# Peeling the first trip of ScalarE's message-tile loop and of VectorE's aggregation loop, with guards on waits whose threshold is zero

A Trainium2 kernel in raw Bass, reviewed for correctness before it was run.

## The reference

~~~python
import numpy as np
import jax
import jax.numpy as jnp
def _softmax(x, axis=-1):
    return jax.nn.softmax(x, axis=axis)
def _gelu(x):
    return jax.nn.gelu(x, approximate=True)
def _silu(x):
    return jax.nn.silu(x)
def _sigmoid(x):
    return jax.nn.sigmoid(x)
def _layernorm(x, axis=-1, eps=1e-05):
    m = jnp.mean(x, axis=axis, keepdims=True)
    v = jnp.var(x, axis=axis, keepdims=True)
    return (x - m) / jnp.sqrt(v + eps)
def _scatter_add(tgt, idx, src, axis=0):
    return tgt.at[idx].add(src)
def _segment_sum(src, seg, n):
    return jax.ops.segment_sum(src, seg, n)
kernel_name = 'mk_gnn_preln_d1_gnn_r8_615f7c'
def setup_inputs(seed: int=0):
    np.random.seed(seed)
    _w = jnp.asarray
    def _rec_inputs():
        import jax
        import jax.numpy as jnp
        _gk = jax.random.key(seed)
        x = -0.0001126 + 1 * jax.random.normal(jax.random.fold_in(_gk, 1), (1250, 768), jnp.float32)
        src = jax.random.randint(jax.random.fold_in(_gk, 2), (20000,), 0, 1250, jnp.int32)
        dst = jnp.minimum((1250 * jax.random.uniform(jax.random.fold_in(_gk, 3), (20000,)) ** 2.0).astype(jnp.int32), 9999)
        _o = jnp.argsort(dst, stable=True)
        src = src[_o]
        dst = dst[_o]
        edge_type_34 = jax.random.randint(jax.random.fold_in(_gk, 12), (20000,), 0, 34, jnp.int32)
        return (x, src, dst, edge_type_34)
    x, src, dst, edge_type_34 = _rec_inputs()
    def _L0_gnn_setup():
        import jax, jax.numpy as jnp
        import numpy as np
        N_NODES = 1250
        N_EDGES = 12500
        N_REL = 34
        DIM = 768
        def _graph_encoder(x, edge_index, edge_type, W_rel, W_root, b_rgcn, W_gcn, b_gcn):
            n = x.shape[0]
            src, dst = (edge_index[0], edge_index[1])
            ones = jnp.ones((src.shape[0],), dtype=x.dtype)
            seg = edge_type * n + dst
            agg = jax.ops.segment_sum(x[src], seg, num_segments=N_REL * n)
            cnt = jax.ops.segment_sum(ones, seg, num_segments=N_REL * n)
            mean = agg.reshape(N_REL, n, -1) / jnp.maximum(cnt, 1.0).reshape(N_REL, n, 1)
            h1 = jnp.einsum('rni,rio->no', mean, W_rel) + x @ W_root + b_rgcn
            xw = h1 @ W_gcn
            deg = jax.ops.segment_sum(ones, dst, num_segments=n) + 1.0
            dinv = jax.lax.rsqrt(deg)
            norm = dinv[src] * dinv[dst]
            out = jax.ops.segment_sum(xw[src] * norm[:, None], dst, num_segments=n)
            out = out + xw * (dinv * dinv)[:, None]
            return out + b_gcn
        key = jax.random.key(seed)
        ks = jax.random.split(key, 6)
        scale = 1.0 / np.sqrt(DIM)
        x = jax.random.normal(ks[0], (N_NODES, DIM), dtype=jnp.float32)
        edge_index = jax.random.randint(ks[1], (2, N_EDGES), 0, N_NODES, dtype=jnp.int32)
        edge_type = jax.random.randint(ks[2], (N_EDGES,), 0, N_REL, dtype=jnp.int32)
        W_rel = jax.random.normal(ks[3], (N_REL, DIM, DIM), dtype=jnp.float32) * scale
        W_root = jax.random.normal(ks[4], (DIM, DIM), dtype=jnp.float32) * scale
        b_rgcn = jnp.zeros((DIM,), dtype=jnp.float32)
        W_gcn = jax.random.normal(ks[5], (DIM, DIM), dtype=jnp.float32) * scale
        b_gcn = jnp.zeros((DIM,), dtype=jnp.float32)
        return {'x': x, 'edge_index': edge_index, 'edge_type': edge_type, 'W_rel': W_rel, 'W_root': W_root, 'b_rgcn': b_rgcn, 'W_gcn': W_gcn, 'b_gcn': b_gcn}
    _L0_gnn_all = _L0_gnn_setup()
    _L0_gnn_in = {k: v for k, v in _L0_gnn_all.items() if k in ('W_rel', 'W_root', 'b_rgcn', 'W_gcn', 'b_gcn')}
    del _L0_gnn_all
    return {'x': x, 'src': src, 'dst': dst, 'edge_type_34': edge_type_34, 'L0_gnn_W_rel': _L0_gnn_in['W_rel'], 'L0_gnn_W_root': _L0_gnn_in['W_root'], 'L0_gnn_b_rgcn': _L0_gnn_in['b_rgcn'], 'L0_gnn_W_gcn': _L0_gnn_in['W_gcn'], 'L0_gnn_b_gcn': _L0_gnn_in['b_gcn']}
def reference(x, src, dst, edge_type_34, L0_gnn_W_rel, L0_gnn_W_root, L0_gnn_b_rgcn, L0_gnn_W_gcn, L0_gnn_b_gcn):
    import jax
    import jax.numpy as jnp
    def _L0_gnn_ref(x, edge_index, edge_type, W_rel, W_root, b_rgcn, W_gcn, b_gcn):
        import jax, jax.numpy as jnp
        import numpy as np
        N_NODES = 1250
        N_EDGES = 12500
        N_REL = 34
        DIM = 768
        def _graph_encoder(x, edge_index, edge_type, W_rel, W_root, b_rgcn, W_gcn, b_gcn):
            n = x.shape[0]
            src, dst = (edge_index[0], edge_index[1])
            ones = jnp.ones((src.shape[0],), dtype=x.dtype)
            seg = edge_type * n + dst
            agg = jax.ops.segment_sum(x[src], seg, num_segments=N_REL * n)
            cnt = jax.ops.segment_sum(ones, seg, num_segments=N_REL * n)
            mean = agg.reshape(N_REL, n, -1) / jnp.maximum(cnt, 1.0).reshape(N_REL, n, 1)
            h1 = jnp.einsum('rni,rio->no', mean, W_rel) + x @ W_root + b_rgcn
            xw = h1 @ W_gcn
            deg = jax.ops.segment_sum(ones, dst, num_segments=n) + 1.0
            dinv = jax.lax.rsqrt(deg)
            norm = dinv[src] * dinv[dst]
            out = jax.ops.segment_sum(xw[src] * norm[:, None], dst, num_segments=n)
            out = out + xw * (dinv * dinv)[:, None]
            return out + b_gcn
        return _graph_encoder(x, edge_index, edge_type, W_rel, W_root, b_rgcn, W_gcn, b_gcn)
    edge_index = jnp.stack([src, dst])
    h = jnp.maximum(_layernorm(x, axis=-1), 0.0)
    x = x + _L0_gnn_ref(h, edge_index, edge_type_34, L0_gnn_W_rel, L0_gnn_W_root, L0_gnn_b_rgcn, L0_gnn_W_gcn, L0_gnn_b_gcn)
    return x
_drawn_inputs = setup_inputs
def setup_inputs(seed=0):
    import zlib
    import numpy as np
    out = dict(_drawn_inputs(seed))
    spreads = {'L0_gnn_b_rgcn': (0.0, 0.1), 'L0_gnn_b_gcn': (0.0, 0.1)}
    factors = {}
    for name, (base, spread) in spreads.items():
        noise = np.random.default_rng([zlib.crc32(name.encode()), seed]).standard_normal(out[name].shape)
        drawn = base * np.exp(spread * noise) if base else spread * noise
        out[name] = jnp.asarray(drawn.astype(out[name].dtype))
    for name, factor in factors.items():
        out[name] = (out[name] * factor).astype(out[name].dtype)
    return out
~~~

## The kernel before

This version passed the check below.

~~~python
import concourse.bass as bass
from concourse import mybir
from contextlib import ExitStack
def relational_gnn_kernel(
    nc: bass.Bass,
    x: bass.AP,
    src: bass.AP,
    dst: bass.AP,
    edge_type: bass.AP,
    W_rel: bass.AP,
    W_root: bass.AP,
    b_rgcn: bass.AP,
    W_gcn: bass.AP,
    b_gcn: bass.AP,
    out: bass.AP,
):
    f32, f32r, f16, i32 = mybir.dt.float32, mybir.dt.float32r, mybir.dt.float16, mybir.dt.int32
    ALU = mybir.AluOpType
    ACT = mybir.ActivationFunctionType
    AX = mybir.AxisListType
    P = 128
    N, D = x.shape
    E = src.shape[0]
    R = W_rel.shape[0]
    ND, NB = 125, 10
    EP, ET = 125, 160
    assert ND * NB == N and EP * ET == E
    KC = D // P
    HALF = D // 2
    BANK = 512
    G = R + NB
    MSG_TILES = (E + R * P) // P
    U = 6
    AGG_TILES = -(-((E + NB * (P - 1)) // P) // U) * U
    TW = 192
    assert MSG_TILES % 2 == 0 and max(MSG_TILES, AGG_TILES) < TW
    LAYERS = R + 2
    WN = KC * D
    EPS = 1e-5
    REL, FIRST, WSLOT, BLK = range(4)
    h_dram = nc.dram_tensor("h_rows", (N, D), f32, kind="Internal").ap()
    msg_dram = nc.dram_tensor("message_rows", (MSG_TILES * P, D), f32, kind="Internal").ap()
    inv_dram = nc.dram_tensor("inverse_counts", (N * R, 1), f32, kind="Internal").ap()
    xw_dram = nc.dram_tensor("xw_rows", (N, D), f32, kind="Internal").ap()
    def nodes(ap):
        return ap.rearrange("(b d) f -> d b f", b=NB)
    def weights(ap):
        return ap.rearrange("(c p) n -> p c n", c=KC)
    with ExitStack() as ctx:
        def sb(name, shape, dt):
            return ctx.enter_context(nc.sbuf_tensor(name, shape, dt))
        def sem(name):
            return ctx.enter_context(nc.semaphore(name))
        ring_at = -(-nc.sbuf_base // 32) * 32
        sb("ring_memory", [P, 4 * WN], f32)
        at = [ring_at, ring_at + 8 * WN]
        def placed(slot, name, shape, dt, size):
            here = at[slot]
            at[slot] += -(-size // 32) * 32
            assert at[slot] <= ring_at + (slot + 1) * 8 * WN
            return nc.alloc_sbuf_tensor_at(name, shape, dt, offset=here)
        wr = nc.alloc_sbuf_tensor_at("w_ring", [P, 2, 2, KC, D], f32r, offset=ring_at)
        wraw = sb("w_raw", [P, KC, D], f32)
        rows6 = wraw
        xt = sb("x_nodes", [ND, NB, D], f32)
        acc = sb("acc", [ND, NB, D], f32)
        rows = [sb(f"h_gathered{u}", [P, D], f32) for u in range(2)]
        ahi = [sb(f"a_hi{u}", [P, KC, P], f32r) for u in range(2)]
        alo = [sb(f"a_lo{u}", [P, KC, P], f32r) for u in range(2)]
        ysb = [sb(f"y_out{u}", [P, D], f32) for u in range(2)]
        idx_src = sb("idx_src", [P, TW], i32)
        idx_cell = sb("idx_cell", [P, TW], i32)
        idx_msg = sb("idx_msg", [P, TW], i32)
        idx_xw = sb("idx_xw", [P, TW], i32)
        dloc = sb("dst_local", [P, TW], f32)
        ctrl = sb("ctrl", [1, 4, TW], i32)
        dinv = sb("dinv", [ND, NB], f32)
        ident = sb("identity", [P, P], f32)
        iota_i = sb("iota_i", [P, R * NB], i32)
        iota_f = sb("iota_f", [P, TW], f32)
        iota_h = sb("iota_h", [P, R * NB], f16)
        part_i = sb("part_i", [P, 1], i32)
        part_f = sb("part_f", [P, 1], f32)
        idxbuf = [sb(f"idxbuf{u}", [P, 1], i32) for u in range(U)]
        cellbuf = [sb(f"cellbuf{u}", [P, 1], i32) for u in range(2)]
        invbuf = [sb(f"invbuf{u}", [P, 1], f32) for u in range(2)]
        selector = [sb(f"selector{u}", [P, P], f32) for u in range(2)]
        psT = [ctx.enter_context(nc.psum_tensor(f"psT{u}", [P, 2 * BANK], f32)) for u in range(2)]
        psY = [ctx.enter_context(nc.psum_tensor(f"psY{u}", [P, 2 * BANK], f32)) for u in range(2)]
        def tview(u, m):
            return psT[u][:, 0:D].rearrange("p (c m) -> p c m", c=KC)[:, :, 0:m]
        def yview(u, m):
            return psY[u][0:m, :].rearrange("p (h n) -> p h n", h=2)[:, :, 0:HALF]
        def halves(ap):
            return ap.rearrange("p (h n) -> p h n", h=2)
        s_edges, s_x, s_bias = sem("edges_loaded"), sem("x_loaded"), sem("bias_loaded")
        s_iota = sem("iota_made")
        s_dve = sem("vector_step")
        s_stats, s_std, s_norm = sem("stats_ready"), sem("std_ready"), sem("norm_ready")
        s_h, s_hst = sem("h_ready"), sem("h_stored")
        s_wload, s_whi, s_wlo = sem("w_loaded"), sem("w_hi_ready"), sem("w_lo_ready")
        s_dT, s_dhi, s_dlo = sem("dense_transposed"), sem("dense_hi"), sem("dense_lo")
        s_dprod, s_dev = sem("dense_product"), sem("dense_evacuated")
        s_sm_in, s_sm = sem("small_operand"), sem("small_product")
        s_hot, s_tab = sem("onehots_ready"), sem("onehots_used")
        s_inv, s_invst = sem("inverse_ready"), sem("inverse_stored")
        s_deg, s_sdeg = sem("degree_ready"), sem("sqrt_degree_ready")
        s_tables = sem("tables_ready")
        s_pidx, s_pidx_m = sem("pool_index_copied"), sem("pool_index_copied_msg")
        s_xb = sem("x_plus_bias")
        s_rows = [sem(f"rows_gathered{u}") for u in range(2)]
        s_invg = [sem(f"inverse_gathered{u}") for u in range(2)]
        s_T, s_hi, s_lo = sem("tile_transposed"), sem("tile_hi"), sem("tile_lo")
        s_prod, s_evac = sem("tile_product"), sem("tile_evacuated")
        s_yst = [sem(f"messages_stored{u}") for u in range(2)]
        s_g6 = [[sem(f"agg{ph}_gathered{u}") for u in range(U)] for ph in range(2)]
        s_ai = [sem(f"agg{ph}_index") for ph in range(2)]
        s_sel = [sem(f"agg{ph}_selector") for ph in range(2)]
        s_ap = [sem(f"agg{ph}_product") for ph in range(2)]
        s_aa = [sem(f"agg{ph}_added") for ph in range(2)]
        s_h1 = sem("h1_complete")
        s_passed = sem("waits_passed")
        s_xw, s_xwst = sem("xw_ready"), sem("xw_stored")
        s_fin, s_out = sem("out_ready"), sem("out_stored")
        prep = ctx.enter_context(ExitStack())
        def tmp(name, shape, dt):
            return prep.enter_context(nc.sbuf_tensor(name, shape, dt))
        edges_i = placed(1, "edges_i", [EP, 3, ET], i32, 12 * ET)
        hot = placed(1, "group_onehot", [EP, G, ET], f32, 4 * G * ET)
        src_f, dst_f, rel_f, blk_f, dp1_f, cell_f = (
            placed(1, name, [EP, ET], f32, 4 * ET) for name in ("src_f", "dst_f", "rel_f", "blk_f", "dp1_f", "cell_f"))
        scan = placed(0, "group_scan", [EP, G * ET], f32, 4 * G * ET)
        pos_f = tmp("pos_f", [EP, 2, ET], f32)
        pos_i = tmp("pos_i", [EP, 2, ET], i32)
        lo_i = pos_f[:, :, :].bitcast(i32)
        lo_f = tmp("lo_f", [EP, 2, ET], f32)
        hi_f = tmp("hi_f", [EP, 2, ET], f32)
        tot = tmp("totals", [EP, G], f32)
        tots = tmp("totals_scan", [EP, G], f32)
        delta = tmp("delta", [EP, G], f32)
        savec = tmp("first_column", [EP, G], f32)
        tri = tmp("tri", [P, P], f32)
        ones = tmp("ones", [P, P], f32)
        c128 = tmp("c128", [P, P], f32)
        mcol = tmp("mask_columns", [P, 8], f32)
        masks = tmp("masks", [G, 3, P], f32)
        ncol = tmp("group_sizes", [G, 4], f32)
        ncol_i = tmp("group_sizes_i", [G, 2], i32)
        tri_t = tmp("tri_tiles", [G, G], f32)
        cmpt = tmp("starts_compared", [G, 2, TW], f32)
        rel_t = tmp("rel_of_tile", [P, TW], f32)
        stats = tmp("bn_stats", [ND, 2, 6], f32)
        mv = tmp("mean_var", [ND, NB, 2], f32)
        nrm = tmp("norm", [ND, 3, NB], f32)
        brow = tmp("b_rgcn_rows", [ND, D], f32)
        bgcn = tmp("b_gcn_rows", [ND, D], f32)
        oh_lo1 = [placed(0, f"oh_lo1{u}", [EP, P], f16, 2 * P) for u in range(2)]
        oh_m1 = [placed(0, f"oh_m1{u}", [EP, 2, MSG_TILES], f16, 4 * MSG_TILES) for u in range(2)]
        oh_lo2 = [placed(0, f"oh_lo2{u}", [EP, P], f16, 2 * P) for u in range(2)]
        oh_m2 = [placed(0, f"oh_m2{u}", [EP, 4, AGG_TILES], f16, 8 * AGG_TILES) for u in range(2)]
        oh_d = [placed(0, f"oh_d{u}", [EP, P], f16, 2 * P) for u in range(2)]
        oh_c = [placed(0, f"oh_c{u}", [EP, NB * R], f16, 2 * NB * R) for u in range(2)]
        cnt = tmp("cell_counts", [ND, NB, R], f32)
        inv = tmp("inverse", [ND, NB, R], f32)
        deg = tmp("degree", [ND, 2, NB], f32)
        block = ctx.enter_context(nc.Block())
        def static_view(t):
            return t[:, :, :].rearrange("p c n -> p (c n)")
        @block.sync
        def _(sp):
            for n, a in enumerate((src, dst, edge_type)):
                sp.dma_start(edges_i[:, n, :], a.rearrange("(p t) -> p t", p=EP)).then_inc(s_edges, 16)
            sp.dma_start(xt[:, :, :], nodes(x)).then_inc(s_x, 16)
            sp.dma_start(wraw[:, :, :], weights(W_root)).then_inc(s_wload, 16)
            sp.dma_start(brow[:, :], b_rgcn.partition_broadcast(ND)).then_inc(s_bias, 16)
            sp.dma_start(bgcn[:, :], b_gcn.partition_broadcast(ND)).then_inc(s_bias, 16)
            sp.wait_ge(s_h, NB)
            sp.dma_start(nodes(h_dram), acc[:, :, :]).then_inc(s_hst, 16)
            with sp.Fori(0, R) as r:
                sp.wait_ge(s_wlo, r + 1)
                sp.wait_ge(s_whi, r + 1)
                sp.dma_start(wraw[:, :, :],
                             W_rel[bass.ds(r, 1), :, :].rearrange("o (c p) n -> p (o c) n", c=KC)
                             ).then_inc(s_wload, 16)
            sp.wait_ge(s_wlo, R + 1)
            sp.wait_ge(s_whi, R + 1)
            sp.dma_start(wraw[:, :, :], weights(W_gcn)).then_inc(s_wload, 16)
            sp.wait_ge(s_xw, NB)
            sp.dma_start(nodes(xw_dram), acc[:, :, :]).then_inc(s_xwst, 16)
            for b in range(NB):
                sp.wait_ge(s_fin, b + 1)
                sp.dma_start(out[b * ND:(b + 1) * ND, :], xt[:, b, :]).then_inc(s_out, 16)
            sp.wait_ge(s_out, 16 * NB)
        @block.gpsimd
        def _(pool):
            nc.gpsimd.iota(iota_i[:, :], [[1, R * NB]], base=0, channel_multiplier=0).then_inc(s_iota, 1)
            nc.gpsimd.iota(part_i[:, :], [[0, 1]], base=0, channel_multiplier=1).then_inc(s_iota, 1)
            pool.wait_ge(s_bias, 32)
            pool.wait_ge(s_h, NB)
            for b in range(NB):
                nc.gpsimd.tensor_tensor(xt[:, b, :], xt[:, b, :], bgcn[:, :], ALU.add).then_inc(s_xb, 1)
            pool.wait_ge(s_tables, 1)
            pool.wait_ge(s_hst, 16)
            pool.wait_ge(s_invst, 16)
            def gather_message_operands(t, u):
                nc.gpsimd.tensor_copy(idxbuf[u][:, :], idx_src[:, bass.ds(t, 1)])
                nc.gpsimd.tensor_copy(cellbuf[u][:, :], idx_cell[:, bass.ds(t, 1)]).then_inc(s_pidx_m, 1)
                pool.wait_ge(s_pidx_m, t + 1)
                pool.sem_inc(s_passed)
                nc.gpsimd.indirect_dma_start(
                    rows[u][:, :], None, h_dram,
                    bass.IndirectOffsetOnAxis(idxbuf[u][:, 0:1], 0)).then_inc(s_rows[u], 16)
                nc.gpsimd.indirect_dma_start(
                    invbuf[u][:, :], None, inv_dram,
                    bass.IndirectOffsetOnAxis(cellbuf[u][:, 0:1], 0)).then_inc(s_invg[u], 16)
            for t in range(2):
                gather_message_operands(t, t)
            with pool.Fori(1, MSG_TILES // 2) as j:
                for u in range(2):
                    pool.wait_ge(s_T, 2 * j + (u - 1))
                    pool.wait_ge(s_evac, 2 * j + (u - 1))
                    gather_message_operands(2 * j + u, u)
            def gather_rows(ph, w, u, index, table):
                nc.gpsimd.tensor_copy(idxbuf[u][:, :], index[:, bass.ds(w, 1)]).then_inc(s_ai[ph], 1)
                pool.wait_ge(s_ai[ph], w + 1)
                pool.sem_inc(s_passed)
                nc.gpsimd.indirect_dma_start(
                    rows6[:, u, :], None, table,
                    bass.IndirectOffsetOnAxis(idxbuf[u][:, 0:1], 0)).then_inc(s_g6[ph][u], 16)
            for ph, index, table in ((0, idx_msg, msg_dram), (1, idx_xw, xw_dram)):
                if ph == 0:
                    for u in range(2):
                        pool.wait_ge(s_yst[u], 16 * (MSG_TILES // 2))
                    pool.wait_ge(s_whi, LAYERS)
                    pool.wait_ge(s_wlo, LAYERS)
                else:
                    pool.wait_ge(s_xwst, 16)
                for u in range(U):
                    gather_rows(ph, u, u, index, table)
                with pool.Fori(1, AGG_TILES // U) as j:
                    for u in range(U):
                        pool.wait_ge(s_ap[ph], U * j + (u - U + 1))
                        gather_rows(ph, U * j + u, u, index, table)
        @block.scalar
        def _(act):
            act.wait_ge(s_stats, 1)
            nc.scalar.activation(nrm[:, 0, :], nrm[:, 1, :], ACT.Sqrt).then_inc(s_std, 1)
            act.wait_ge(s_norm, 1)
            act.wait_ge(s_x, 16)
            for b in range(NB):
                nc.scalar.activation(acc[:, b, :], xt[:, b, :], ACT.Relu, bias=nrm[:, 2, b:b + 1],
                                     scale=nrm[:, 1, b:b + 1]).then_inc(s_h, 1)
            act.wait_ge(s_wload, 16)
            nc.scalar.copy(wr[:, 0, 0, :, :], wraw[:, :, :]).then_inc(s_whi, 1)
            def dense_hi(b, n):
                act.wait_ge(s_dT, n + 1)
                if n >= 2:
                    act.wait_ge(s_dprod, n - 1)
                nc.scalar.copy(ahi[b % 2][:, :, 0:ND], tview(b % 2, ND)).then_inc(s_dhi, 1)
            for b in range(NB):
                dense_hi(b, b)
            act.wait_ge(s_deg, 1)
            nc.scalar.activation(deg[:, 1, :], deg[:, 0, :], ACT.Sqrt).then_inc(s_sdeg, 1)
            act.wait_ge(s_inv, 1)
            act.dma_start(inv_dram.rearrange("(b d r) o -> d b (r o)", b=NB, r=R),
                          inv[:, :, :]).then_inc(s_invst, 16)
            act.wait_ge(s_wload, 32)
            nc.scalar.copy(wr[:, 1, 0, :, :], wraw[:, :, :]).then_inc(s_whi, 1)
            act.wait_ge(s_tables, 1)
            def tile_hi(t, u):
                act.wait_ge(s_T, t + 1)
                nc.scalar.copy(ahi[u][:, :, :], tview(u, P)).then_inc(s_hi, 1)
            def split_next_hi(t):
                first = act.value_load(ctrl[0:1, FIRST, bass.ds(t, 1)], min_val=0, max_val=1)
                rel = act.value_load(ctrl[0:1, REL, bass.ds(t, 1)], min_val=0, max_val=R - 1)
                slot = act.value_load(ctrl[0:1, WSLOT, bass.ds(t, 1)], min_val=0, max_val=1)
                with act.If(first == 1):
                    act.wait_ge(s_prod, t)
                    act.wait_ge(s_wload, rel * 16 + 48)
                    nc.scalar.copy(wr[:, bass.ds(1 - slot, 1), 0, :, :].rearrange("p o c n -> p (o c) n"),
                                   wraw[:, :, :]).then_inc(s_whi, 1)
            def tile_out(t, u, count):
                act.wait_ge(s_prod, t + 1)
                act.wait_ge(s_invg[u], 16 * count)
                act.wait_ge(s_yst[u], 16 * (count - 1))
                nc.scalar.activation(halves(ysb[u][:, :]), yview(u, P), ACT.Copy,
                                     scale=invbuf[u][:, 0:1]).then_inc(s_evac, 1)
                act.wait_ge(s_evac, t + 1)
                act.dma_start(msg_dram[bass.ds(t * P, P), :], ysb[u][:, :]).then_inc(s_yst[u], 16)
            tile_hi(0, 0)
            with act.Fori(0, MSG_TILES // 2 - 1) as j:
                for u in range(2):
                    act.wait_ge(s_prod, 2 * j + u)
                    tile_hi(2 * j + (u + 1), 1 - u)
                    split_next_hi(2 * j + u)
                    tile_out(2 * j + u, u, j + 1)
            t = MSG_TILES - 2
            act.wait_ge(s_prod, t)
            tile_hi(t + 1, 1)
            split_next_hi(t)
            tile_out(t, 0, MSG_TILES // 2)
            split_next_hi(t + 1)
            tile_out(t + 1, 1, MSG_TILES // 2)
            def gcn_out(b):
                act.wait_ge(s_dprod, NB + b + 1)
                nc.scalar.activation(halves(acc[:, b, :]), yview(b % 2, ND), ACT.Copy,
                                     scale=dinv[:, b:b + 1]).then_inc(s_xw, 1)
            for b in range(NB):
                dense_hi(b, NB + b)
                if b:
                    gcn_out(b - 1)
            gcn_out(NB - 1)
        @block.vector
        def _(dve):
            chain = [0]
            V = nc.vector
            def step(ins):
                chain[0] += 1
                ins.then_inc(s_dve, 1)
                dve.wait_ge(s_dve, chain[0])
            dve.wait_ge(s_x, 16)
            for b in range(NB):
                V.bn_stats(stats[:, 0, :], xt[:, b, 0:HALF])
                step(V.bn_stats(stats[:, 1, :], xt[:, b, HALF:D]))
                step(V.bn_aggr(mv[:, b, :], stats[:, :, :].rearrange("p a b -> p (a b)")))
            V.tensor_scalar(nrm[:, 1, :], mv[:, :, 1], EPS, None, ALU.add).then_inc(s_stats, 1)
            dve.wait_ge(s_std, 1)
            step(V.reciprocal(nrm[:, 1, :], nrm[:, 0, :]))
            V.scalar_tensor_tensor(nrm[:, 2, :], mv[:, :, 0], -1.0, nrm[:, 1, :],
                                   ALU.mult, ALU.mult).then_inc(s_norm, 1)
            dve.wait_ge(s_iota, 2)
            V.tensor_copy(part_f[:, :], part_i[:, :])
            V.tensor_copy(iota_h[:, :], iota_i[:, :])
            V.memset(ones[:, :], 1.0)
            V.memset(c128[:, :], float(P))
            step(V.tensor_copy(iota_f[:, :], iota_i[:, 0:TW]))
            V.tensor_scalar(tri[:, :], iota_f[:, 0:P], part_f[:, 0:1], None, ALU.is_gt)
            V.tensor_scalar(mcol[:, 0:1], part_f[:, :], 1.0, None, ALU.is_ge)
            V.tensor_scalar(mcol[:, 1:2], part_f[:, :], float(R), None, ALU.is_lt)
            V.tensor_scalar(mcol[:, 2:3], part_f[:, :], float(R + 1), None, ALU.is_ge)
            step(V.tensor_scalar(ident[:, :], iota_f[:, 0:P], part_f[:, 0:1], None, ALU.is_equal))
            V.tensor_scalar(masks[:, 0, :], ones[0:G, :], mcol[0:G, 0:1], mcol[0:G, 1:2], ALU.mult, ALU.mult)
            V.tensor_scalar(masks[:, 1, :], ones[0:G, :], mcol[0:G, 1:2], None, ALU.mult)
            step(V.tensor_scalar(masks[:, 2, :], ones[0:G, :], mcol[0:G, 2:3], None, ALU.mult))
            def dense_lo(b, n):
                dve.wait_ge(s_dhi, n + 1)
                V.tensor_tensor(alo[b % 2][:, :, 0:ND], tview(b % 2, ND), ahi[b % 2][:, :, 0:ND].bitcast(f32),
                                ALU.subtract).then_inc(s_dlo, 1)
            def split_lo(slot):
                return V.tensor_tensor(wr[:, slot, 1, :, :], wraw[:, :, :],
                                       wr[:, slot, 0, :, :].bitcast(f32), ALU.subtract)
            def edges_to_float():
                dve.wait_ge(s_edges, 48)
                V.tensor_copy(src_f[:, :], edges_i[:, 0, :])
                V.tensor_copy(dst_f[:, :], edges_i[:, 1, :])
                step(V.tensor_copy(rel_f[:, :], edges_i[:, 2, :]))
            def node_block():
                step(V.tensor_scalar(blk_f[:, :], dst_f[:, :], float(ND), None, ALU.is_ge))
                for k in range(2, NB):
                    step(V.scalar_tensor_tensor(blk_f[:, :], dst_f[:, :], float(k * ND), blk_f[:, :],
                                                ALU.is_ge, ALU.add))
                step(V.scalar_tensor_tensor(dp1_f[:, :], blk_f[:, :], -float(ND), dst_f[:, :],
                                            ALU.mult, ALU.add))
                V.scalar_tensor_tensor(cell_f[:, :], blk_f[:, :], float(R), rel_f[:, :], ALU.mult, ALU.add)
                step(V.tensor_scalar(dp1_f[:, :], dp1_f[:, :], 1.0, None, ALU.add))
            def relation_onehot():
                step(V.tensor_tensor(hot[:, 0:R, :], rel_f[:, :].unsqueeze(1).broadcast_to((EP, R, ET)),
                                     iota_f[0:EP, 0:R].unsqueeze(2).broadcast_to((EP, R, ET)), ALU.is_equal))
            def block_onehot():
                step(V.tensor_tensor(hot[:, R:G, :], blk_f[:, :].unsqueeze(1).broadcast_to((EP, NB, ET)),
                                     iota_f[0:EP, 0:NB].unsqueeze(2).broadcast_to((EP, NB, ET)), ALU.is_equal))
            def totals():
                step(V.tensor_reduce(tot[:, :], hot[:, :, :], AX.X, ALU.add))
                step(V.tensor_tensor_scan(tots[:, :], tot[:, :], tot[:, :], 0.0, ALU.add, ALU.max))
            dve.wait_ge(s_whi, 1)
            split_lo(0).then_inc(s_wlo, 1)
            dve.wait_ge(s_bias, 32)
            between = [edges_to_float, node_block, relation_onehot, block_onehot, totals]
            def root_out(b):
                dve.wait_ge(s_dprod, b + 1)
                dve.wait_ge(s_hst, 16)
                V.tensor_tensor(halves(acc[:, b, :]), yview(b % 2, ND), halves(brow[:, :]),
                                ALU.add).then_inc(s_dev, 1)
            for b in range(NB):
                dense_lo(b, b)
                if b:
                    root_out(b - 1)
                if between:
                    between.pop(0)()
            root_out(NB - 1)
            V.tensor_copy(tri_t[:, :], tri[0:G, 0:G]).then_inc(s_sm_in, 1)
            dve.wait_ge(s_sm, 1)
            step(V.tensor_scalar(ncol[:, 0:1], psY[0][0:G, 0:1], float(P - 1), None, ALU.add))
            step(V.tensor_copy(ncol_i[:, 0:1], ncol[:, 0:1]))
            step(V.tensor_scalar(ncol_i[:, 1:2], ncol_i[:, 0:1], 7, None, ALU.arith_shift_right))
            step(V.tensor_copy(ncol[:, 1:2], ncol_i[:, 1:2]))
            step(V.tensor_scalar(ncol[:, 2:3], ncol[:, 1:2], mcol[0:G, 1:2], None, ALU.max))
            step(V.tensor_scalar(tri_t[:, 0:R], tri_t[:, 0:R], ncol[:, 2:3], None, ALU.mult))
            step(V.tensor_scalar(tri_t[:, R:G], tri_t[:, R:G], ncol[:, 2:3], masks[:, 2, 0:1],
                                 ALU.mult, ALU.mult))
            step(V.tensor_scalar(mcol[0:G, 3:4], part_f[0:G, :], float(R), None, ALU.is_equal))
            step(V.tensor_scalar(mcol[0:G, 4:5], ncol[:, 2:3], mcol[0:G, 3:4], None, ALU.mult))
            V.scalar_tensor_tensor(tri_t[:, R:G], tri[0:G, R:G], mcol[0:G, 4:5], tri_t[:, R:G],
                                   ALU.mult, ALU.add).then_inc(s_sm_in, 1)
            dve.wait_ge(s_sm, 2)
            step(V.tensor_tensor(delta[:, :], psY[1][0:EP, 8:8 + G], tots[:, :], ALU.subtract))
            step(V.tensor_tensor(delta[:, :], delta[:, :], tot[:, :], ALU.add))
            step(V.tensor_copy(savec[:, :], hot[:, :, 0]))
            V.tensor_tensor(hot[:, 0:1, 0], savec[:, 0:1], delta[:, 0:1], ALU.add)
            step(V.tensor_tensor(hot[:, 1:G, 0], savec[:, 1:G], delta[:, 1:G], ALU.add))
            step(V.tensor_tensor(hot[:, 1:G, 0], hot[:, 1:G, 0], delta[:, 0:G - 1], ALU.subtract))
            hot2 = hot[:, :, :].rearrange("p g t -> p (g t)")
            step(V.tensor_tensor_scan(scan[:, :], hot2, hot2, 0.0, ALU.add, ALU.bypass))
            step(V.tensor_copy(hot[:, :, 0], savec[:, :]))
            step(V.tensor_tensor(scan[:, :], scan[:, :], hot2, ALU.mult))
            scan3 = scan[:, :].rearrange("p (g t) -> p t g", g=G)
            V.tensor_reduce(pos_f[:, 0, :], scan3[:, :, 0:R], AX.X, ALU.add)
            step(V.tensor_reduce(pos_f[:, 1, :], scan3[:, :, R:G], AX.X, ALU.add))
            step(V.tensor_scalar(pos_i[:, :, :], pos_f[:, :, :], -1.0, None, ALU.add))
            step(V.tensor_scalar(lo_i, pos_i[:, :, :], P - 1, None, ALU.bitwise_and))
            step(V.tensor_scalar(pos_i[:, :, :], pos_i[:, :, :], 7, None, ALU.arith_shift_right))
            V.tensor_copy(lo_f[:, :, :], lo_i)
            step(V.tensor_copy(hi_f[:, :, :], pos_i[:, :, :]))
            dve.wait_ge(s_sm, 3)
            step(V.tensor_copy(ncol[:, 3:4], psY[1][0:G, BANK:BANK + 1]))
            V.tensor_scalar(cmpt[:, 0, :], iota_f[0:G, :], ncol[:, 3:4], None, ALU.is_ge)
            V.tensor_scalar(cmpt[:, 1, :], iota_f[0:G, :], ncol[:, 3:4], None,
                            ALU.is_equal).then_inc(s_sm_in, 1)
            dve.wait_ge(s_sm, 6)
            V.tensor_copy(ctrl[0:1, REL, :], psY[0][0:1, 64:64 + TW])
            V.tensor_copy(ctrl[0:1, FIRST, :], psY[0][0:1, BANK:BANK + TW])
            V.tensor_copy(ctrl[0:1, BLK, :], psY[1][0:1, BANK:BANK + TW])
            V.tensor_copy(rel_t[:, :], psY[0][:, 64:64 + TW])
            step(V.tensor_scalar(ctrl[0:1, WSLOT, :], psY[0][0:1, 64:64 + TW], 1.0, None, ALU.add))
            step(V.tensor_scalar(ctrl[0:1, WSLOT, :], ctrl[0:1, WSLOT, :], 1, None, ALU.bitwise_and))
            def onehots(c, u):
                def col(a):
                    return a[:, bass.ds(c, 1)]
                V.tensor_scalar(oh_lo1[u][:, :], iota_h[0:EP, 0:P], col(lo_f[:, 0, :]), None, ALU.is_equal)
                for n, val in enumerate((src_f, dst_f)):
                    V.tensor_scalar(oh_m1[u][:, n, :], iota_h[0:EP, 0:MSG_TILES], col(hi_f[:, 0, :]),
                                    col(val[:, :]), ALU.is_equal, ALU.mult)
                V.tensor_scalar(oh_lo2[u][:, :], iota_h[0:EP, 0:P], col(lo_f[:, 1, :]), None, ALU.is_equal)
                for n, val in enumerate((hi_f[:, 0, :], lo_f[:, 0, :], dp1_f[:, :], src_f[:, :])):
                    V.tensor_scalar(oh_m2[u][:, n, :], iota_h[0:EP, 0:AGG_TILES], col(hi_f[:, 1, :]),
                                    col(val), ALU.is_equal, ALU.mult)
                V.tensor_scalar(oh_d[u][:, :], iota_h[0:EP, 1:P + 1], col(dp1_f[:, :]), None, ALU.is_equal)
                V.tensor_scalar(oh_c[u][:, :], iota_h[0:EP, :], col(cell_f[:, :]), None,
                                ALU.is_equal).then_inc(s_hot, 1)
            for c in range(2):
                onehots(c, c)
            with dve.Fori(1, ET // 2) as j:
                for u in range(2):
                    dve.wait_ge(s_tab, 2 * j + (u - 1))
                    onehots(2 * j + u, u)
            for a in (idx_src, idx_cell, idx_msg, idx_xw):
                V.memset(a[:, :], 0)
            step(V.memset(dloc[:, :], -1.0))
            dve.wait_ge(s_tab, ET)
            V.tensor_copy(idx_src[:, 0:MSG_TILES], psT[0][:, 0:MSG_TILES])
            step(V.scalar_tensor_tensor(idx_cell[:, 0:MSG_TILES], psT[0][:, MSG_TILES:2 * MSG_TILES], float(R),
                                        rel_t[:, 0:MSG_TILES], ALU.mult, ALU.add))
            A = AGG_TILES
            step(V.tensor_copy(rel_t[:, 0:A], psT[1][:, A:2 * A]))
            V.scalar_tensor_tensor(idx_msg[:, 0:A], psT[1][:, 0:A], float(P), rel_t[:, 0:A],
                                   ALU.mult, ALU.add)
            V.tensor_scalar(dloc[:, 0:A], psT[1][:, 2 * A:3 * A], -1.0, None, ALU.add)
            V.tensor_copy(idx_xw[:, 0:A], psT[1][:, BANK:BANK + A])
            step(V.tensor_copy(cnt[:, :, :], psT[0][0:ND, BANK:BANK + NB * R].rearrange("p (b r) -> p b r", b=NB)))
            V.tensor_reduce(deg[:, 0, :], cnt[:, :, :], AX.X, ALU.add)
            step(V.tensor_scalar(inv[:, :, :], cnt[:, :, :], 1.0, None, ALU.max))
            V.tensor_scalar(deg[:, 0, :], deg[:, 0, :], 1.0, None, ALU.add).then_inc(s_deg, 1)
            V.reciprocal(inv[:, :, :], inv[:, :, :]).then_inc(s_inv, 1)
            V.memset(selector[0][0:1, 0:1], 0.0).then_inc(s_tables, 1)
            dve.wait_ge(s_sdeg, 1)
            step(V.reciprocal(dinv[:, :], deg[:, 1, :]))
            dve.wait_ge(s_whi, 2)
            split_lo(1).then_inc(s_wlo, 1)
            def tile_lo(t, u):
                dve.wait_ge(s_hi, t + 1)
                V.tensor_tensor(alo[u][:, :, :], tview(u, P), ahi[u][:, :, :].bitcast(f32),
                                ALU.subtract).then_inc(s_lo, 1)
            def split_next_lo(t):
                first = dve.value_load(ctrl[0:1, FIRST, bass.ds(t, 1)], min_val=0, max_val=1)
                rel = dve.value_load(ctrl[0:1, REL, bass.ds(t, 1)], min_val=0, max_val=R - 1)
                slot = dve.value_load(ctrl[0:1, WSLOT, bass.ds(t, 1)], min_val=0, max_val=1)
                with dve.If(first == 1):
                    dve.wait_ge(s_whi, rel + 3)
                    dve.sem_inc(s_passed)
                    V.tensor_tensor(
                        wr[:, bass.ds(1 - slot, 1), 1, :, :].rearrange("p o c n -> p (o c) n"), wraw[:, :, :],
                        wr[:, bass.ds(1 - slot, 1), 0, :, :].rearrange("p o c n -> p (o c) n").bitcast(f32),
                        ALU.subtract).then_inc(s_wlo, 1)
            tile_lo(0, 0)
            with dve.Fori(0, MSG_TILES // 2 - 1) as j:
                for u in range(2):
                    tile_lo(2 * j + (u + 1), 1 - u)
                    split_next_lo(2 * j + u)
            tile_lo(MSG_TILES - 1, 1)
            split_next_lo(MSG_TILES - 2)
            split_next_lo(MSG_TILES - 1)
            def aggregate(ph):
                def select(w, u):
                    V.tensor_scalar(selector[u][:, :], iota_f[:, 0:P], dloc[:, bass.ds(w, 1)], None,
                                    ALU.is_equal).then_inc(s_sel[ph], 1)
                def add(w, u):
                    blk = dve.value_load(ctrl[0:1, BLK, bass.ds(w, 1)], min_val=0, max_val=NB - 1)
                    dve.wait_ge(s_ap[ph], w + 1)
                    dve.wait_ge(s_aa[ph], w)
                    into = acc[:, bass.ds(blk, 1), :].rearrange("p o (h n) -> p (o h) n", h=2)
                    V.tensor_tensor(into, yview(u, ND), into, ALU.add).then_inc(s_aa[ph], 1)
                select(0, 0)
                with dve.Fori(0, AGG_TILES // 2) as j:
                    for u in range(2):
                        select(2 * j + (u + 1), 1 - u)
                        add(2 * j + u, u)
                dve.wait_ge(s_aa[ph], AGG_TILES)
            aggregate(0)
            V.memset(selector[0][0:1, 0:1], 0.0).then_inc(s_h1, 1)
            for b in range(NB):
                dense_lo(b, NB + b)
            dve.wait_ge(s_xw, NB)
            dve.wait_ge(s_xwst, 16)
            aggregate(1)
            dve.wait_ge(s_xb, NB)
            for b in range(NB):
                V.scalar_tensor_tensor(xt[:, b, :], acc[:, b, :], dinv[:, b:b + 1], xt[:, b, :],
                                       ALU.mult, ALU.add).then_inc(s_fin, 1)
        @block.tensor
        def _(pe):
            mm = nc.tensor.matmul
            def transpose_block(b, n):
                if n >= 2:
                    pe.wait_ge(s_dlo, n - 1)
                for c in range(KC):
                    last = nc.tensor.transpose(tview(b % 2, ND)[:, c, :], acc[:, b, c * P:(c + 1) * P],
                                               ident[0:ND, 0:ND])
                last.then_inc(s_dT, 1)
            def product(a, m, w_hi, w_lo, u):
                for h in range(2):
                    o = psY[u][0:m, h * BANK:h * BANK + HALF]
                    for c in range(KC):
                        hi, lo = ahi[a][:, c, 0:m], alo[a][:, c, 0:m]
                        mm(o, hi, w_hi(c, h), start=(c == 0), stop=False)
                        mm(o, hi, w_lo(c, h), start=False, stop=False)
                        last = mm(o, lo, w_hi(c, h), start=False, stop=(c == KC - 1))
                return last
            def static_w(slot, part):
                return lambda c, h: wr[:, slot, part, c, h * HALF:(h + 1) * HALF]
            def dense(slot, n0, layer, ready, freed):
                for b in range(NB + 1):
                    if b < NB:
                        ready(b)
                        transpose_block(b, n0 + b)
                    if b >= 1:
                        k = b - 1
                        pe.wait_ge(s_dlo, n0 + k + 1)
                        if k == 0:
                            pe.wait_ge(s_wlo, layer + 1)
                        freed(k)
                        product(k % 2, ND, static_w(slot, 0), static_w(slot, 1), k % 2).then_inc(s_dprod, 1)
            def h_ready(b):
                if b == 0:
                    pe.wait_ge(s_dve, 2 * NB + 3)
                pe.wait_ge(s_h, b + 1)
            def root_freed(k):
                if k >= 2:
                    pe.wait_ge(s_dev, k - 1)
            dense(0, 0, 0, h_ready, root_freed)
            pe.wait_ge(s_dev, NB)
            pe.wait_ge(s_sm_in, 1)
            mm(psY[0][0:G, 0:1], tot[:, :], ones[0:EP, 0:1], start=True, stop=True).then_inc(s_sm, 1)
            pe.wait_ge(s_sm_in, 2)
            o = psY[1][0:EP, 8:8 + G]
            mm(o, tri[0:EP, 0:EP], tot[:, :], start=True, stop=False)
            mm(o, c128[0:G, 0:EP], tri_t[:, :], start=False, stop=True).then_inc(s_sm, 1)
            mm(psY[1][0:G, BANK:BANK + 1], tri_t[:, :], ones[0:G, 0:1], start=True, stop=True).then_inc(s_sm, 1)
            pe.wait_ge(s_sm_in, 3)
            mm(psY[0][:, 64:64 + TW], masks[:, 0, :], cmpt[:, 0, :], start=True, stop=True).then_inc(s_sm, 1)
            mm(psY[0][:, BANK:BANK + TW], masks[:, 1, :], cmpt[:, 1, :], start=True, stop=True).then_inc(s_sm, 1)
            mm(psY[1][:, BANK:BANK + TW], masks[:, 2, :], cmpt[:, 0, :], start=True, stop=True).then_inc(s_sm, 1)
            def move(u, start, stop):
                T1, A3 = 2 * MSG_TILES, 3 * AGG_TILES
                m2 = oh_m2[u][:, :, :].rearrange("p v t -> p (v t)")
                mm(psT[0][:, 0:T1], oh_lo1[u][:, :], oh_m1[u][:, :, :].rearrange("p v t -> p (v t)"),
                   start=start, stop=stop)
                mm(psT[1][:, 0:A3], oh_lo2[u][:, :], m2[:, 0:A3], start=start, stop=stop)
                mm(psT[1][:, BANK:BANK + AGG_TILES], oh_lo2[u][:, :], m2[:, A3:], start=start, stop=stop)
                mm(psT[0][:, BANK:BANK + NB * R], oh_d[u][:, :], oh_c[u][:, :], start=start,
                   stop=stop).then_inc(s_tab, 1)
            pe.wait_ge(s_hot, 1)
            move(0, True, False)
            with pe.Fori(0, ET // 2 - 1) as j:
                for u in (1, 0):
                    pe.wait_ge(s_hot, 2 * j + (2 if u else 3))
                    move(u, False, False)
            pe.wait_ge(s_hot, ET)
            move(1, False, True)
            def tile_transpose(t, u, count):
                pe.wait_ge(s_rows[u], 16 * count)
                for c in range(KC):
                    last = nc.tensor.transpose(tview(u, P)[:, c, :], rows[u][:, c * P:(c + 1) * P], ident[:, :])
                last.then_inc(s_T, 1)
            def tile_product(t, u):
                rel = pe.value_load(ctrl[0:1, REL, bass.ds(t, 1)], min_val=0, max_val=R - 1)
                slot = pe.value_load(ctrl[0:1, WSLOT, bass.ds(t, 1)], min_val=0, max_val=1)
                pe.wait_ge(s_lo, t + 1)
                pe.wait_ge(s_wlo, rel + 2)
                part = [wr[:, bass.ds(slot, 1), k, :, :].rearrange("p o c n -> p (o c) n") for k in range(2)]
                product(u, P, lambda c, h: part[0][:, c, h * HALF:(h + 1) * HALF],
                        lambda c, h: part[1][:, c, h * HALF:(h + 1) * HALF], u).then_inc(s_prod, 1)
            pe.wait_ge(s_tables, 1)
            tile_transpose(0, 0, 1)
            tile_transpose(1, 1, 1)
            tile_product(0, 0)
            pe.wait_ge(s_lo, 1)
            tile_transpose(2, 0, 2)
            tile_product(1, 1)
            with pe.Fori(1, MSG_TILES // 2 - 1) as j:
                for u in range(2):
                    pe.wait_ge(s_lo, 2 * j + u)
                    tile_transpose(2 * j + (u + 1), 1 - u, j + 1 + u)
                    pe.wait_ge(s_evac, 2 * j + (u - 1))
                    tile_product(2 * j + u, u)
            t = MSG_TILES - 2
            pe.wait_ge(s_lo, t)
            tile_transpose(t + 1, 1, MSG_TILES // 2)
            pe.wait_ge(s_evac, t - 1)
            tile_product(t, 0)
            pe.wait_ge(s_evac, t)
            tile_product(t + 1, 1)
            pe.wait_ge(s_evac, MSG_TILES)
            def aggregate(ph):
                def sums(w, u, count):
                    pe.wait_ge(s_sel[ph], w + 1)
                    pe.wait_ge(s_g6[ph][u], 16 * count)
                    for h in range(2):
                        last = mm(psY[u % 2][0:ND, h * BANK:h * BANK + HALF], selector[u % 2][:, 0:ND],
                                  rows6[:, u, :][:, h * HALF:(h + 1) * HALF], start=True, stop=True)
                    last.then_inc(s_ap[ph], 1)
                for u in range(U):
                    if u >= 2:
                        pe.wait_ge(s_aa[ph], u - 1)
                    sums(u, u, 1)
                with pe.Fori(1, AGG_TILES // U) as j:
                    for u in range(U):
                        pe.wait_ge(s_aa[ph], U * j + (u - 1))
                        sums(U * j + u, u, j + 1)
            aggregate(0)
            pe.wait_ge(s_h1, 1)
            def xw_freed(k):
                if k >= 2:
                    pe.wait_ge(s_xw, k - 1)
            dense((R + 1) % 2, NB, R + 1, lambda b: None, xw_freed)
            aggregate(1)
_INS = ['x', 'src', 'dst', 'edge_type_34', 'L0_gnn_W_rel', 'L0_gnn_W_root', 'L0_gnn_b_rgcn', 'L0_gnn_W_gcn',
        'L0_gnn_b_gcn']
_OUTS = [((1250, 768), 'float32')]
def kernel(**inputs):
    import numpy as _np
    import concourse.bacc as _bacc
    from concourse import mybir as _mybir
    from concourse.bass_utils import run_bass_kernel_spmd as _run
    nc = _bacc.Bacc("TRN2", target_bir_lowering=False, num_devices=1)
    arrays, args = {}, []
    for name in _INS:
        a = _np.ascontiguousarray(inputs[name])
        arrays[f"in_{name}_dram"] = a
        args.append(nc.dram_tensor(f"in_{name}_dram", a.shape, _mybir.dt.from_np(a.dtype), kind="ExternalInput").ap())
    for i, (shape, dtype) in enumerate(_OUTS):
        dt = _mybir.dt.from_np(_np.dtype(dtype))
        args.append(nc.dram_tensor(f"out_{i}_dram", shape, dt, kind="ExternalOutput").ap())
    relational_gnn_kernel(nc, *args)
    r = _run(nc, [arrays], core_ids=[0])
    got = tuple(r.results[0][f"out_{i}_dram"] for i in range(len(_OUTS)))
    return got[0]
~~~

## The change

The change removes every semaphore wait whose threshold would be zero on a loop's first trip. ScalarE handles message tiles 0 and 1 in straight-line code and enters its loop at `j = 1`. VectorE does the same for aggregation tiles 0 and 1 in both phases. The helpers skip a wait only when the tile number or the store count is a Python integer that makes the threshold zero, so work and order stay as they were.

~~~diff
--- before.py
+++ after.py
@@ -274,22 +274,31 @@
                 first = act.value_load(ctrl[0:1, FIRST, bass.ds(t, 1)], min_val=0, max_val=1)
                 rel = act.value_load(ctrl[0:1, REL, bass.ds(t, 1)], min_val=0, max_val=R - 1)
                 slot = act.value_load(ctrl[0:1, WSLOT, bass.ds(t, 1)], min_val=0, max_val=1)
                 with act.If(first == 1):
-                    act.wait_ge(s_prod, t)
+                    if not (isinstance(t, int) and t == 0):
+                        act.wait_ge(s_prod, t)
                     act.wait_ge(s_wload, rel * 16 + 48)
                     nc.scalar.copy(wr[:, bass.ds(1 - slot, 1), 0, :, :].rearrange("p o c n -> p (o c) n"),
                                    wraw[:, :, :]).then_inc(s_whi, 1)
             def tile_out(t, u, count):
                 act.wait_ge(s_prod, t + 1)
                 act.wait_ge(s_invg[u], 16 * count)
-                act.wait_ge(s_yst[u], 16 * (count - 1))
+                if not (isinstance(count, int) and count == 1):
+                    act.wait_ge(s_yst[u], 16 * (count - 1))
                 nc.scalar.activation(halves(ysb[u][:, :]), yview(u, P), ACT.Copy,
                                      scale=invbuf[u][:, 0:1]).then_inc(s_evac, 1)
                 act.wait_ge(s_evac, t + 1)
                 act.dma_start(msg_dram[bass.ds(t * P, P), :], ysb[u][:, :]).then_inc(s_yst[u], 16)
             tile_hi(0, 0)
-            with act.Fori(0, MSG_TILES // 2 - 1) as j:
+            tile_hi(1, 1)
+            split_next_hi(0)
+            tile_out(0, 0, 1)
+            act.wait_ge(s_prod, 1)
+            tile_hi(2, 0)
+            split_next_hi(1)
+            tile_out(1, 1, 1)
+            with act.Fori(1, MSG_TILES // 2 - 1) as j:
                 for u in range(2):
                     act.wait_ge(s_prod, 2 * j + u)
                     tile_hi(2 * j + (u + 1), 1 - u)
                     split_next_hi(2 * j + u)
@@ -505,13 +514,17 @@
                                     ALU.is_equal).then_inc(s_sel[ph], 1)
                 def add(w, u):
                     blk = dve.value_load(ctrl[0:1, BLK, bass.ds(w, 1)], min_val=0, max_val=NB - 1)
                     dve.wait_ge(s_ap[ph], w + 1)
-                    dve.wait_ge(s_aa[ph], w)
+                    if not (isinstance(w, int) and w == 0):
+                        dve.wait_ge(s_aa[ph], w)
                     into = acc[:, bass.ds(blk, 1), :].rearrange("p o (h n) -> p (o h) n", h=2)
                     V.tensor_tensor(into, yview(u, ND), into, ALU.add).then_inc(s_aa[ph], 1)
                 select(0, 0)
-                with dve.Fori(0, AGG_TILES // 2) as j:
+                for w in range(2):
+                    select(w + 1, 1 - w)
+                    add(w, w)
+                with dve.Fori(1, AGG_TILES // 2) as j:
                     for u in range(2):
                         select(2 * j + (u + 1), 1 - u)
                         add(2 * j + u, u)
                 dve.wait_ge(s_aa[ph], AGG_TILES)
~~~

## The check

The check is the build for the chip, then a run in the instruction-level simulator with its race detector on. The run must end, and the outputs must be finite and agree with the reference within bounds. The ways it can end:

A. it passes
B. a data race: two accesses to the same memory (SBUF, PSUM or DRAM) that nothing orders, a PSUM bank conflict among them
C. a semaphore race: a wait that different increments can meet, or an increment or clear that is not ordered with a wait and can change what the wait sees
D. deadlock or hang: instructions wait on each other for ever, whether the build finds the cycle, the simulator stops, or the run times out
E. NaN or inf turns up in an output or on the way
F. wrong values: finite, but they differ from the reference by more than the check allows
G. a read of memory that was never written or still holds another tile's data, or an access out of bounds
H. the build refuses the kernel: no space, an operand or instruction that the hardware rules do not allow, or a check of the builder such as low-precision accumulation
I. the chip stops the program with an error

## The review, before the run

**Sizes.** `MSG_TILES` = (20000 + 34·128)//128 = 190. `AGG_TILES` = ceil(166/6)·6 = 168. Both are even and below `TW` = 192.

**ScalarE trip coverage.** The old `Fori(0, 94)` covered tiles 0..187.
- The peel runs `tile_hi(1,1)`, `split_next_hi(0)`, `tile_out(0,0,1)`, `wait_ge(s_prod, 1)`, `tile_hi(2,0)`, `split_next_hi(1)`, `tile_out(1,1,1)`. That is the old `j = 0` body in its old order.
- `Fori(1, 94)` covers 2..187 and the tail covers 188 and 189.
- `s_hi` and `s_evac` still reach 190, and each `s_yst[u]` reaches 95·16.

**Waits dropped on ScalarE.** Three thresholds disappear, and all were zero: `s_prod >= 0` at loop entry, `s_prod >= t` with t = 0, and `s_yst >= 16*(count-1)` with count = 1. A zero threshold acquires no increment, so no ordering is lost. The `isinstance` guards cannot fire inside the loop, where `t` and `count` are register expressions, nor in the tail, where they are 188, 189 and 95.

**Weight ring at tile 0.** Relation 0 starts at tile 0, so `first` is 1, `rel` 0 and `slot` 1. `split_next_hi(0)` therefore writes ring slot 0.
- Slot 0 held W_root, `scan` and the one-hots.
- The last one-hot read is covered by `dve.wait_ge(s_tab, ET)` ahead of the `s_tables` increment, and ScalarE has waited on `s_tables`. The W_root products precede that on PE.
- PE's first message product reads slot 1, so `s_prod` is not needed here.
- `wait_ge(s_wload, rel*16+48)` becomes 48, the load of W_rel[1]. SP issues it once `s_whi` and `s_wlo` reach 2, and both increments precede this point. There is no cycle.

**`ahi`/`psT`.** `tile_hi(1,1)` overwrites `ahi[1]`, last read by the root product, again behind `s_tables`. `tile_hi(2,0)` overwrites `ahi[0]`, read by message product 0, and the retained `act.wait_ge(s_prod, 1)` orders it. `s_T >= 3` orders the transpose into `psT[0]`.

**`ysb` and `psY`.** `ysb[0]` and `ysb[1]` have no earlier store in flight. `tile_out` still waits for `s_prod` and `s_invg` before reading PSUM and the scale. It still waits for `s_evac >= t + 1` before the store.

**Startup progress.** PE's `tile_transpose(2, 0, 2)` needs the second gather. That gather needs `s_evac >= 1` from `tile_out(0,0,1)`, which of the products needs only product 0. The order is unchanged.

**Aggregation.** The sequence select(0), select(1), add(0), select(2), add(1) matches the old first trip.
- `select(2, 0)` overwrites `selector[0]` after add(0) waited for `s_ap >= 1`.
- add(1) still waits for `s_aa >= 1`, so two adds into the same block of `acc` remain ordered. Only the zero wait for add(0) is gone.
- The first read of `acc` follows `s_dev` through PE and `s_sm` in phase 0, and `s_xw` in phase 1. The Trainium skill's VectorE page says back-to-back VectorE instructions do not by themselves make a read after write safe. These chains supply the waits.
- `s_aa` totals 2 + 166 = 168, matching the final wait. The last select reads `dloc[:, 168]`, initialised to -1.

**Build.** A static tile number with `bass.ds` and `value_load` already appears in ScalarE's tail and in PE's peel. `Fori` from 1 already appears on PE and Pool. The extra registers are short-lived.

**Least trusted place.** `add(0, 0)` and `split_next_hi(0)` now have one wait in front of an instruction with a register-held address. VectorE's `split_next_lo` puts `dve.sem_inc(s_passed)` between such a wait and its instruction. However, `onehots` already follows one register wait with a register-addressed operand, and the `msg_dram` store does the same. In `split_next_hi`, the `s_wload` wait next to the copy is unchanged. The pattern is therefore not new.

**Numerics.** Operations and their order are unchanged.

Chances: A 0.92, B 0.02, C 0.015, D 0.015, E 0.003, F 0.007, G 0.005, H 0.012, I 0.003.

Forecast: A

## The result

The version passed the check.

## Which parts matter

Each of these was run through the same check:

- the change without its part at lines 278 to 278 (from `act.wait_ge(s_prod, t)`) of the kernel before: passed the check
- the change without its part at lines 285 to 285 (from `act.wait_ge(s_yst[u], 16 * (count - 1))`) of the kernel before: passed the check
- the change without its part at lines 509 to 509 (from `dve.wait_ge(s_aa[ph], w)`) of the kernel before: passed the check

## Why

The change moves the first trip of two loops into straight-line code and skips waits that cannot block. Order and counts must then match the version before, which passed.

**ScalarE trips.** `MSG_TILES` is 190, so the old `Fori(0, 94)` ran tiles 0 to 187. The peel does tiles 0 and 1, `Fori(1, 94)` does 2 to 187, and the tail does 188 and 189. The `s_evac` total stays at 190, which PE's `pe.wait_ge(s_evac, MSG_TILES)` needs. Leaving the loop start at 0 would have run tiles 0 and 1 twice and put `s_hi` and `s_evac` ahead of the tiles they stand for (not run).

**Order inside the peel.** This is the riskiest place. In code order, ScalarE runs `tile_out(0, 0, 1)` and then `tile_hi(2, 0)`.
- `tile_hi(2, 0)` needs `s_T` at 3, from PE's `tile_transpose(2, 0, 2)`.
- That transpose needs the second gather into `rows[0]`.
- Pool's first trip, j = 1 and u = 0, waits for `s_evac` at 2·1 − 1 = 1 before that gather.
- Only `tile_out(0, 0, 1)` supplies that increment. It needs product 0, which PE issues before the transpose of tile 2.

Putting `tile_hi(2, 0)` ahead of `tile_out(0, 0, 1)` would have closed a cycle through ScalarE, PE and Pool (not run).

**Reuse of `ahi[0]`.** `tile_hi(2, 0)` overwrites the operand of product 0. `tile_out(0, 0, 1)` has already waited on `act.wait_ge(s_prod, t + 1)`, which is 1, and the peel repeats `act.wait_ge(s_prod, 1)`.

**Weight ring.** Tile 0 belongs to relation 0, with `WSLOT` 1, so `split_next_hi(0)` fills slot 0. The slot's earlier contents are W_root, `scan` and the one-hots. PE's root products and moves stand before `dve.wait_ge(s_tab, ET)`, and `s_tables` is raised after that wait. ScalarE waits on `s_tables` before tile 0. The raw weights are guarded by `act.wait_ge(s_wload, rel * 16 + 48)`, which stays. Dropping that wait along with the guarded one would have left the copy unordered with the load of `wraw` (not run).

**Guards.** Each guard tests `isinstance(..., int)` as well as the equality, so it can fire only on a Python integer. Inside the loops `t` and `count` are register expressions, so their waits remain, and the tail uses 188, 189 and 95. A guard that also skipped later counts would have let ScalarE overwrite `ysb[u]` while its store was in flight (not run).

**Aggregation.** The peel gives select(1), add(0), select(2), add(1), and `Fori(1, 84)` does the remaining 166 adds. `s_aa` reaches 168, as `dve.wait_ge(s_aa[ph], AGG_TILES)` expects. add(1) still waits for `s_aa` at 1, so two adds into one block of `acc` stay ordered. `select(2, 0)` overwrites `selector[0]` only after add(0) waited for `s_ap` at 1.

**What the runs decide.** Each guard was undone alone, restoring its zero-threshold waits in the code outside the loops, and each version passed. The three guards are therefore not individually needed, and such a wait is accepted there. The version before also passed with zero thresholds on a loop's first trip.

**Not settled.** All three guards undone together, either peel alone, and other edge lists were not run. No run shows a gain from the change.

## On a chip

The dropped waits had threshold 0, so by the code they ordered nothing and their absence should not change results on a chip. No chip run or timing is shown, so whether the longer straight-line code runs faster or slower rests on nothing shown.

## The review in hindsight

The forecast of A was right. The deciding step was "A zero threshold acquires no increment, so no ordering is lost", together with the trip count showing that tiles 0 to 189 are each handled once. The pass of the change agrees that the dropped waits carried no needed ordering; the three runs with a guard undone show that restoring the waits of one guard does no harm. The startup check was also to the point: it noted that the second gather needs `s_evac >= 1` from `tile_out(0,0,1)`, which is why the order inside the peel matters.

One step was right but named a repeated wait. The review says of `tile_hi(2,0)` that "the retained `act.wait_ge(s_prod, 1)` orders it". By code order `tile_out(0, 0, 1)`, just above, has already waited for `s_prod` at `t + 1` = 1, so the retained wait is a repeat. The conclusion is unaffected.

One statement is loose. Of `s_whi` and `s_wlo` at 2 the review says that "both increments precede this point". By the code, `s_wlo` reaches 2 in VectorE's `split_lo(1)`, which follows the `s_tables` increment, and nothing orders it before ScalarE reaches `split_next_hi(0)`. Past `s_tables` it waits on another engine only through `s_sdeg` and `s_whi`, which ScalarE raises before tile 0, so the conclusion that there is no cycle holds.

The place named as least trusted, a register-addressed instruction behind a single wait, was closed by pointing to existing uses of the same pattern, and the pass is consistent with that.

## What to carry to other kernels

When a first trip is peeled, write out the old trip's sequence on each engine, compare it with the peel line by line, and check that the totals of every semaphore are unchanged. For each wait that is dropped, compute its threshold at that trip; by the code, one that is 0 orders nothing, and here restoring each guarded one alone changed no verdict. Check also that a Python-level guard cannot fire where the tile number is a loop register.
